# A change to a kernel

A Trainium2 kernel in Tile for eight cores. Each change is traced through the code before it is run; then its result is given, and at the end why.

## The inputs

From the reference program:

~~~python
kernel_name = 'mk_audio_tower_d1_tok_audfeat512_r4_32d3b5'
~~~

The reference program's inputs, by name, type and shape, before any split over the cores:

~~~text
x: bfloat16 [128, 256, 128]
L0_tok_W: bfloat16 [1, 128]
L0_tok_b: bfloat16 [1]
L0_attn_W_Q: bfloat16 [128, 128]
L0_attn_W_K: bfloat16 [128, 128]
L0_attn_W_V: bfloat16 [128, 128]
L0_attn_W_G: bfloat16 [128, 128]
L0_attn_W_O: bfloat16 [128, 128]
L0_attn_gn_weight: bfloat16 [128]
L0_attn_gn_bias: bfloat16 [128]
L0_ffn_Wg: bfloat16 [128, 8]
L0_ffn_W1: bfloat16 [8, 128, 512]
L0_ffn_b1: bfloat16 [8, 512]
L0_ffn_W2: bfloat16 [8, 512, 128]
L0_ffn_b2: bfloat16 [8, 128]
L0_ffn_ln_g: bfloat16 [128]
L0_ffn_ln_b: bfloat16 [128]
L0_ffn_out_g: bfloat16 [128]
L0_ffn_out_b: bfloat16 [128]
~~~

## The kernel

This version passes the check below.

~~~python
import heapq
import numpy as np
import ml_dtypes
from concourse import mybir
BF = mybir.dt.bfloat16
F32 = mybir.dt.float32
U32 = mybir.dt.uint32
I32 = mybir.dt.int32
ACT = mybir.ActivationFunctionType
OP = mybir.AluOpType
EPS = 1e-5
G = 2
NB = 16
NBG = NB // G
TG = 512 // G
TI = TG // 128
NBLK = 2 * NBG
PREP = 0.9
LEAD = 5
def input_shard_spec():
    return {"x": (("core_a", "core_b", "hbm"), None, None)}
class Plan:
    def __init__(self):
        self.free = {}
        self.now = 0.0
        self.lag = 0.0
        self.local = {}
        self.heap = []
        self.count = 0
    def op(self, eng, dur):
        nominal = self.local.get(eng, self.now)
        start = max(nominal, self.free.get(eng, 0.0))
        self.local[eng] = nominal + dur
        self.free[eng] = start + dur
        if eng != "P":
            self.lag = max(self.lag, start - nominal)
    def launch(self, t, gen, bias=0.0):
        heapq.heappush(self.heap, (t + bias, self.count, t, bias, gen))
        self.count += 1
    def run(self):
        while self.heap:
            _, k, t, bias, gen = heapq.heappop(self.heap)
            self.now, self.lag, self.local = t, 0.0, {}
            try:
                t = t + next(gen)
            except StopIteration:
                continue
            t += self.lag
            heapq.heappush(self.heap, (t + bias, k, t, bias, gen))
class Engine:
    def __init__(self, eng, key, plan):
        self.eng, self.key, self.plan = eng, key, plan
    def __getattr__(self, name):
        fn = getattr(self.eng, name)
        def call(*args, **kw):
            out = kw["out"] if "out" in kw else args[0]
            n = int(np.prod(out.shape[1:]))
            if self.key == "T":
                dur = 0.005 if "tile_position" in kw and out.shape[0] == 32 else 0.0007 * n + 0.01
            elif self.key == "S":
                dur = 0.055 + 0.00083 * n
            elif self.key == "V":
                dur = 0.066 + 0.00105 * n
            else:
                dur = 0.66 if kw.get("op") == OP.pow else 0.4
            self.plan.op(self.key, dur)
            return fn(*args, **kw)
        return call
def _consts():
    p = np.arange(128)
    ident = np.eye(128, dtype=np.float32)
    g16 = np.where((p[:, None] // 16) == np.arange(8)[None, :], 1.0 / 16, 0.0)
    gam = 1.0 - np.exp2(-5.0 - np.arange(8))
    t = np.arange(32)
    d = t[None, :] - t[:, None]
    decay = np.stack([np.where(d >= 0, np.exp(d * np.log(gm)), 0.0) * 0.25 for gm in gam], axis=1)
    decay = np.tile(decay.reshape(32, 256), (4, 1))
    dmask = np.zeros((128, NBLK), np.float32)
    rowoff = np.zeros((128, 1), np.float32)
    for i in range(NBLK):
        r = 32 * (i % 4) + i // 4
        dmask[r, i] = 1.0
        rowoff[r] = 128.0 * (i % 2)
    c1 = np.concatenate([ident, dmask, g16], axis=1).astype(ml_dtypes.bfloat16)
    bmask = ((p[:, None] // 32) % 2 == np.arange(2)[None, :]).astype(np.float32)
    iot = np.stack([2.0 * p, 2.0 * p + 1], axis=1)
    e8 = np.tile(np.arange(8)[None, :], (128, 1))
    cf = np.concatenate([iot, rowoff, np.full((128, 1), EPS), e8, np.full((128, 16), -0.5),
                         np.full((128, 4), 0.5), bmask], axis=1).astype(np.float32)
    return c1, cf, decay.astype(np.float32)
def kernel(tc, ins, outs):
    nc = tc.nc
    Y = nc.sync
    plan = Plan()
    V, S, P, T = nc.vector, nc.scalar, nc.gpsimd, nc.tensor
    x, out = ins["x"], outs[0]
    c1n, cfn, dcn = _consts()
    c1d = nc.inline_tensor(c1n, name="c1d")
    dcd = nc.inline_tensor(dcn, name="dcd")
    cfd = nc.inline_tensor(cfn, name="cfd")
    with tc.sbuf_pool(name="w", bufs=1) as wp, tc.sbuf_pool(name="s", bufs=1) as sp, \
            tc.psum_pool(name="ps", bufs=1) as pp:
        turn = [0, 0]
        def bank(k, shape, dt, name):
            return pp.tile(shape, dt, name=name, offset=2048 * k)
        def single(g, shape, dt, name):
            turn[g] += 1
            return bank(2 * g + turn[g] % 2, shape, dt, name)
        def double(k, shape, dt, name):
            return bank(4 + 2 * (k % 2), shape, dt, name)
        xs = wp.tile([128, NB, 2, 128], BF, name="xs")
        c1 = wp.tile([128, c1n.shape[1]], BF, name="c1")
        decay = wp.tile([128, 8, 32], F32, name="decay")
        cf = wp.tile([128, cfn.shape[1]], F32, name="cf")
        wz = wp.tile([128, 63], BF, name="wz")
        onesb = wp.tile([128, 128], BF, name="onesb")
        wkqg = wp.tile([128, 5, 128], BF, name="wkqg")
        wvi = wp.tile([128, 2, 128], BF, name="wvi")
        vz = [wp.tile([128, TI, 2, 4, 64], BF, name=f"vz{g}") for g in range(G)]
        onesrow = wp.tile([1, 512], BF, name="onesrow")
        o128 = wp.tile([1, 128], BF, name="o128")
        V.memset(onesb[:], 1.0)
        V.memset(wz[:], 0.0)
        V.memset(wkqg[:, 0:4, :], 0.0)
        for g in range(G):
            V.memset(vz[g][:], 0.0)
        V.memset(onesrow[:], 1.0)
        V.memset(o128[:], 1.0 / 128)
        vec = wp.tile([128, 4], BF, name="vec")
        col = lambda n: ins[n].rearrange("(d o) -> d o", o=1)
        wqkvg = wp.tile([128, 4, 128], BF, name="wqkvg")
        w1 = wp.tile([128, 8, 512], BF, name="w1")
        b1 = wp.tile([1, 4096], BF, name="b1")
        gnb = wp.tile([1, 128], BF, name="gnb")
        wg = wp.tile([128, 8], BF, name="wg")
        b2 = wp.tile([8, 128], BF, name="b2")
        wo0 = wp.tile([128, 128], BF, name="wo0")
        ogb = wp.tile([128, 2, 128], BF, name="ogb")
        w2 = wp.tile([128, 8, 4, 128], BF, name="w2")
        def load_x(q):
            Y.dma_start(out=xs[:, 4 * q:4 * q + 4, :, :].rearrange("p b r d -> p b (r d)"),
                        in_=x[4 * q:4 * q + 4].rearrange("b (p r) d -> p b (r d)", r=2))
        def load_w1(q):
            Y.dma_start(out=w1[:, 2 * q:2 * q + 2, :], in_=ins["L0_ffn_W1"][2 * q:2 * q + 2].rearrange("e d h -> d e h"))
        def load_w(eng, i):
            eng.dma_start(out=wqkvg[:, i, :], in_=ins["L0_attn_W_" + "KQVG"[i]][:, :])
        S.dma_start(out=c1[:], in_=c1d[:, :])
        load_x(0)
        load_x(1)
        S.dma_start(out=wz[:, 31:32], in_=ins["L0_tok_W"].rearrange("o d -> d o"))
        P.dma_start(out=vec[:, 0:1], in_=col("L0_ffn_ln_g"))
        load_w(Y, 2)
        S.dma_start(out=cf[:], in_=cfd[:, :])
        S.preload_act_table(ACT.Gelu_apprx_tanh)
        P.dma_start(out=vec[:, 1:2], in_=col("L0_ffn_ln_b"))
        load_w(Y, 1)
        load_w(P, 0)
        load_w1(0)
        P.dma_start(out=b1[:], in_=ins["L0_ffn_b1"].rearrange("(o e) h -> o (e h)", o=1))
        load_w1(1)
        load_w(P, 3)
        load_x(2)
        P.dma_start(out=vec[:, 2:3], in_=col("L0_attn_gn_weight"))
        load_x(3)
        P.dma_start(out=decay[:].rearrange("p h t -> p (h t)"), in_=dcd[:, :])
        Y.dma_start(out=wo0[:], in_=ins["L0_attn_W_O"][:, :])
        P.dma_start(out=gnb[:], in_=ins["L0_attn_gn_bias"].rearrange("(o d) -> o d", o=1))
        load_w1(2)
        load_w1(3)
        Y.dma_start(out=wg[:], in_=ins["L0_ffn_Wg"][:, :])
        Y.dma_start(out=b2[:], in_=ins["L0_ffn_b2"][:, :])
        Y.dma_start(out=ogb[:, 0, :], in_=ins["L0_ffn_out_g"].rearrange("(o d) -> o d", o=1).broadcast_to([128, 128]))
        Y.dma_start(out=ogb[:, 1, :], in_=ins["L0_ffn_out_b"].rearrange("(o d) -> o d", o=1).broadcast_to([128, 128]))
        for q in range(2):
            Y.dma_start(out=w2[:, 4 * q:4 * q + 4].rearrange("p e c d -> p e (c d)"),
                        in_=ins["L0_ffn_W2"][4 * q:4 * q + 4].rearrange("e (p c) d -> p e (c d)", c=4))
        identb, dmask, g16 = c1[:, 0:128], c1[:, 128:128 + NBLK], c1[:, 128 + NBLK:136 + NBLK]
        iot, rowoff, epsc, e8, mh, ph, bmask = (cf[:, 0:2], cf[:, 2:3], cf[:, 3:4], cf[:, 4:12], cf[:, 12:28], cf[:, 28:32],
                                                cf[:, 32:34])
        identf = wp.tile([128, 128], F32, name="identf")
        jcb = wp.tile([128, 128], BF, name="jcb")
        vecf = wp.tile([128, 4], F32, name="vecf")
        mm = wp.tile([128, 128], BF, name="mm")
        lnb128 = wp.tile([128, 1], F32, name="lnb128")
        wgf = wp.tile([128, 8], F32, name="wgf")
        wo = wp.tile([128, 128], BF, name="wo")
        w1p = wp.tile([128, 8, 512], BF, name="w1p")
        lng, lnb, gnw = (vecf[:, i:i + 1] for i in range(3))
        st = [dict() for _ in range(G)]
        def prep_a():
            V.tensor_scalar(out=jcb[:], in0=identb, scalar1=-1.0 / 128, scalar2=None, op0=OP.add)
            P.tensor_copy(out=wvi[:, 1, :], in_=identb)
            P.tensor_copy(out=identf[:], in_=identb)
            yield 2.4
            V.tensor_copy(out=vecf[:, 0:2], in_=vec[:, 0:2])
            V.tensor_scalar(out=lnb128[:], in0=lnb, scalar1=1.0 / 128, scalar2=None, op0=OP.mult)
            V.tensor_scalar(out=mm[:], in0=jcb[:], scalar1=lng, scalar2=lnb128[:], op0=OP.mult, op1=OP.add)
            yield 5.0
            P.tensor_copy(out=vecf[:, 2:3], in_=vec[:, 2:3])
            P.tensor_scalar(out=wo[:], in0=wo0[:], scalar1=0.5, scalar2=None, op0=OP.mult)
            yield 5.0
            P.tensor_copy(out=wgf[:], in_=wg[:])
        def centre():
            ps = bank(2, [128, 3, 128], F32, "wps")
            T.matmul(ps[:].rearrange("p a b -> p (a b)"), lhsT=jcb[:], rhs=wqkvg[:, 0:3].rearrange("p a b -> p (a b)"), start=True, stop=True)
            yield 0.6
            vs = wp.tile([128, 8], F32, name="vs")
            vc = wp.tile([128, 128], F32, name="vc")
            S.copy(out=vc[:], in_=ps[:, 2, :])
            yield 0.35
            V.tensor_reduce(out=vs[:], in_=vc[:].rearrange("p (h k) -> p h k", k=16), axis=mybir.AxisListType.X, op=OP.add)
            pr2 = lambda a: a.rearrange("p (g r k) -> p g r k", r=2, k=32)
            for r in range(2):
                S.copy(out=pr2(wkqg[:, 2 + r, :])[:, :, r, :], in_=pr2(ps[:, 1, :])[:, :, r, :])
            pr = lambda a: a.rearrange("p (h e k) -> p h e k", e=2, k=16)
            for e in range(2):
                S.copy(out=pr(wkqg[:, e, :])[:, :, e, :], in_=pr(ps[:, 0, :])[:, :, e, :])
            yield 0.35
            V.scalar_tensor_tensor(out=wvi[:, 0, :].rearrange("p (h k) -> p h k", k=16),
                                   in0=vs[:].unsqueeze(2).broadcast_to([128, 8, 16]), scalar=-1.0 / 16,
                                   in1=vc[:].rearrange("p (h k) -> p h k", k=16), op0=OP.mult, op1=OP.add)
        def warm(n):
            ps = bank(7, [128, 512], F32, "warm")
            for _ in range(n):
                T.matmul(ps[:].rearrange("p (a b) -> p a b", a=4), lhsT=onesb[:], rhs=onesb[:].unsqueeze(1).broadcast_to([128, 4, 128]), start=True, stop=True)
            yield 0.1
        def centre_gate():
            ps = bank(3, [128, 128], F32, "wpg")
            T.matmul(ps[:], lhsT=jcb[:], rhs=wqkvg[:, 3, :], start=True, stop=True)
            yield 0.4
            S.copy(out=wkqg[:, 4, :], in_=ps[:])
        def prep_w1(es, k):
            for e in es:
                ps = bank(k + e % 2, [128, 512], F32, "w1ps")
                T.matmul(ps[:], lhsT=mm[:], rhs=w1[:, e, :], start=True, stop=False)
                T.matmul(ps[:], lhsT=o128[:], rhs=b1[:, 512 * e:512 * e + 512], start=False, stop=True)
                yield PREP
                S.copy(out=w1p[:, e, :], in_=ps[:])
        def front(g):
            t, b0, s = str(g), g * NBG, st[g]
            sb = lambda shape, dt, name: sp.tile(shape, dt, name=name + t)
            xT = sb([128, NBG, 2, 128], BF, "xT")
            for q in range(2):
                dst = xT[:, 4 * q:4 * q + 4].rearrange("p b r t -> p (b r t)")
                tp = [bank((2 * q if g == 0 else (2, 6)[q]) + k, [128, 512], BF, "tp") for k in range(2)]
                for bl in range(4):
                    for r in range(2):
                        c = (bl % 2 * 2 + r) * 128
                        T.transpose(tp[bl // 2][:, c:c + 128], xs[:, b0 + 4 * q + bl, r, :], identb)
                if q == 0:
                    yield 1.0
                V.tensor_copy(out=dst[:, 0:512], in_=tp[0][:])
                S.copy(out=dst[:, 512:1024], in_=tp[1][:])
            yield 1.0
            sc = single(g, [128, 128], F32, "sc")
            for i in range(NBLK):
                bl, half = i // 2, i % 2
                j, k = i % 4, i // 4
                T.matmul(sc[32 * j:32 * j + 32, :].rearrange("p (t r) -> p r t", r=2), lhsT=wz[:, 31 - k:63 - k],
                         rhs=xT[:, bl, :, 64 * half:64 * half + 64],
                         start=(k == 0), stop=(k == NBLK // 4 - 1), tile_position=(0, 32 * j))
                if i == 7:
                    yield 0.8
            yield 0.5
            if g == 0:
                launch(0.0, prep_w1(range(0, 3), 6))
                launch(1.3, centre())
                launch(2.2, centre_gate())
            m = sb([128, 2, 8], F32, "m")
            idx = sb([128, 2, 8], U32, "idx")
            mr = sb([128, 128], F32, "mr")
            V.max(out=m[:, 0, :], in_=sc[:])
            yield 0.33
            V.match_replace(out=mr[:], in_to_replace=m[:, 0, :], in_values=sc[:], imm_value=-3.0e38)
            yield 0.2
            V.max_index(out=idx[:, 0, :], in_max=m[:, 0, :], in_values=sc[:])
            V.max(out=m[:, 1, :], in_=mr[:])
            yield 0.53
            V.max_index(out=idx[:, 1, :], in_max=m[:, 1, :], in_values=mr[:])
            yield 0.33
            ir = sb([128, NBLK, 16], BF, "ir")
            V.scalar_tensor_tensor(out=ir[:], in0=idx[:].rearrange("p a b -> p (a b)").unsqueeze(1).broadcast_to([128, NBLK, 16]),
                                   scalar=rowoff, in1=dmask.unsqueeze(2).broadcast_to([128, NBLK, 16]), op0=OP.add, op1=OP.mult)
            yield 0.55
            ib = single(g, [128, NBLK * 16], F32, "ib")
            T.matmul(ib[:], lhsT=onesb[:], rhs=ir[:].rearrange("p i j -> p (i j)"), start=True, stop=True)
            yield 0.4
            ibs = sb([128, NBLK * 16], BF, "ibs")
            S.copy(out=ibs[:], in_=ib[:])
            yield 0.42
            oh = sb([128, 2, NBG, 32], BF, "oh")
            for r in range(2):
                V.tensor_scalar(out=oh[:, r].rearrange("p b j -> p (b j)"), in0=ibs[:], scalar1=iot[:, r:r + 1], scalar2=None, op0=OP.is_equal)
            yield 0.55
            hp = single(g, [128, TG], F32, "hp")
            for b in range(NBG):
                for r in range(2):
                    T.matmul(hp[:, 32 * b:32 * b + 32], lhsT=xs[:, b0 + b, r, :], rhs=oh[:, r, b, :], start=(r == 0), stop=(r == 1))
            yield 0.65
            hT = sb([128, TG], BF, "hT")
            S.copy(out=hT[:], in_=hp[:])
            yield 0.45
            hv = []
            for i in range(TI):
                hv.append(single(g, [128, 2, 128], F32, f"hv{i}"))
                T.matmul(hv[i][:].rearrange("p a b -> p (a b)"), lhsT=hT[:, 128 * i:128 * i + 128],
                         rhs=wvi[:].rearrange("p a b -> p (a b)"), start=True, stop=True)
            kq = double(g, [128, 4, TG], F32, "kq")
            for i in (2, 3, 0, 1):
                T.matmul(kq[:, i, :], lhsT=wkqg[:, i, :], rhs=hT[:], start=True, stop=True)
            if g == 0:
                launch(0.0, prep_w1(range(3, 4), 6))
            yield 0.45
            s6 = sb([128, TI, 6], F32, "s6a")
            mv = sb([128, TI, 2], F32, "mva")
            for i in range(TI):
                V.bn_stats(out=s6[:, i, :], in_=hv[i][:, 1, :])
            yield 0.4
            for i in range(TI):
                V.bn_aggr(out=mv[:, i, :], in_=s6[:, i, :])
            kE = sb([128, 2, TG], BF, "kE")
            qT = sb([128, 2, TG], BF, "qT")
            S.copy(out=qT[:], in_=kq[:, 2:4, :])
            S.copy(out=kE[:], in_=kq[:, 0:2, :])
            yield 0.3
            ve = sb([128, TI], F32, "ve")
            r2 = sb([128, TI], F32, "r2")
            rs = sb([128, TI], F32, "rs")
            er = sb([128, TI], F32, "er")
            r2m = sb([128, TI, 2], F32, "r2m")
            V.tensor_scalar(out=ve[:], in0=mv[:, :, 1], scalar1=EPS, scalar2=None, op0=OP.add)
            yield 0.2
            P.tensor_tensor(out=rs[:], in0=ve[:], in1=mh[:, 0:TI], op=OP.pow)
            P.tensor_scalar(out=er[:], in0=ve[:], scalar1=EPS, scalar2=None, op0=OP.mult)
            V.reciprocal(out=r2[:], in_=ve[:])
            yield 0.2
            V.tensor_tensor(out=r2m[:], in0=r2[:].unsqueeze(2).broadcast_to([128, TI, 2]), in1=bmask.unsqueeze(1).broadcast_to([128, TI, 2]), op=OP.mult)
            yield 0.2
            for i in range(TI):
                src = hv[i][:, 0, :].rearrange("p (h e k) -> p h e k", e=2, k=16)
                dst = [vz[g][:, i, r].rearrange("p h (x k) -> p h x k", k=16)[:, :, ::3, :] for r in range(2)]
                for r in range(2):
                    if i == 0:
                        V.tensor_scalar(out=dst[r], in0=src, scalar1=r2m[:, i, r:r + 1], scalar2=None, op0=OP.mult)
                    else:
                        S.activation(out=dst[r], in_=src, func=ACT.Copy, scale=r2m[:, i, r:r + 1])
            pm = sb([128, 2, TI, 2, 2, 32], BF, "pm")
            s_ = double(g, [128, 2, 512], F32, "s_")
            for i in range(TI):
                for r in range(2):
                    for e in range(2):
                        for bl in range(4):
                            for gg in range(2):
                                b, c = 4 * i + bl, 32 * (4 * i + 2 * r + e)
                                T.matmul(s_[32 * bl:32 * bl + 32, gg, c:c + 32], lhsT=kE[64 * gg:64 * gg + 64, e, 32 * b:32 * b + 32],
                                         rhs=qT[64 * gg:64 * gg + 64, r, 32 * b:32 * b + 32], start=True, stop=True,
                                         tile_position=(64 * gg, 32 * bl))
            yield 0.6
            for i in range(TI):
                V.tensor_tensor(out=pm[:, :, i].rearrange("p g r e t -> p g (r e t)"), in0=s_[:, :, 128 * i:128 * i + 128],
                                in1=decay[:].rearrange("p (g h) t -> p g (h t)", g=2), op=OP.mult)
            xa = sb([128, TI, 128], BF, "xa")
            for i in range(TI):
                S.activation(out=xa[:, i, :], in_=hv[i][:, 1, :], func=ACT.Copy, scale=rs[:, i:i + 1])
            yield 0.85
            rp = double(g, [128, 2, 512], F32, "rp")
            for i in range(TI):
                for bp in range(2):
                    for e in range(2):
                        for hp_ in range(4):
                            for g2 in range(2):
                                c = 32 * (2 * i + bp)
                                T.matmul(rp[32 * hp_:32 * hp_ + 32, g2, c:c + 32], lhsT=vz[g][64 * g2:64 * g2 + 64, i, bp, hp_, 32 * e:32 * e + 32],
                                         rhs=pm[64 * g2:64 * g2 + 64, hp_ // 2, i, hp_ % 2, e, :], start=(e == 0), stop=(e == 1),
                                         tile_position=(64 * g2, 32 * hp_))
            R = single(g, [128, TG], BF, "R")
            for i in range(TI):
                T.transpose(R[:, 128 * i:128 * i + 128], xa[:, i, :], identb)
            yield 0.55
            rpv = rp[:, :, 0:128].rearrange("p g (i x) -> p i g x", i=TI)
            shp = lambda a: a.rearrange("p (i g x) -> p i g x", i=TI, g=2)
            sq = sb([128, TG], BF, "sq")
            S.activation(out=shp(sq[:]), in_=rpv, func=ACT.Square)
            yield 0.45
            rgb = single(g, [128, 512], F32, "rgb")
            vr = rgb[:, TG:TG + TI * 8].rearrange("p (i h) -> p i h", i=TI)
            for i in range(TI):
                T.matmul(vr[:, i, :], lhsT=sq[:, 128 * i:128 * i + 128], rhs=g16, start=True, stop=True)
            xaT = sb([128, TG], BF, "xaT")
            S.copy(out=xaT[:], in_=R[:])
            yield 0.35
            vre = sb([128, TI, 8], F32, "vre")
            rgt = sb([128, TI, 8], F32, "rgt")
            ta = sb([128, TI, 8], F32, "ta")
            rc = sb([128, TG], F32, "rc")
            V.tensor_tensor(out=vre[:], in0=vr, in1=er[:].unsqueeze(2).broadcast_to([128, TI, 8]), op=OP.add)
            yield 0.2
            V.tensor_scalar(out=rgt[:].bitcast(I32), in0=vre[:].bitcast(I32), scalar1=-0.5, scalar2=1597463007.0, op0=OP.mult, op1=OP.add)
            gp = single(g, [128, TG], F32, "gp")
            T.matmul(gp[:], lhsT=wkqg[:, 4, :], rhs=xaT[:], start=True, stop=False)
            T.matmul(gp[:], lhsT=gnb[:], rhs=onesrow[:, :TG], start=False, stop=False)
            yield 0.2
            if g == 0:
                launch(0.0, prep_w1(range(4, 5), 6))
            for k in range(2):
                V.tensor_tensor(out=ta[:], in0=rgt[:], in1=rgt[:], op=OP.mult)
                yield 0.21
                V.scalar_tensor_tensor(out=ta[:], in0=ta[:], scalar=-0.5, in1=vre[:], op0=OP.mult, op1=OP.mult)
                yield 0.21
                V.scalar_tensor_tensor(out=rgt[:], in0=ta[:], scalar=1.5, in1=rgt[:], op0=OP.add, op1=OP.mult)
                yield 0.21
            rgx = sb([128, TI, 8, 16], BF, "rgx")
            V.tensor_copy(out=rgx[:], in_=rgt[:].unsqueeze(3).broadcast_to([128, TI, 8, 16]))
            V.tensor_scalar(out=shp(rc[:]), in0=rpv, scalar1=gnw, scalar2=None, op0=OP.mult)
            yield 0.35
            for i in range(TI):
                T.matmul(rgb[:, 128 * i:128 * i + 128], lhsT=rgx[:, i].rearrange("p h k -> p (h k)"), rhs=identb, start=True, stop=True)
            yield 0.4
            nrm = sb([128, TG], BF, "nrm")
            V.tensor_tensor(out=nrm[:], in0=rgb[:, 0:TG], in1=rc[:], op=OP.mult)
            s["free"] = True
            yield 0.5
            T.matmul(gp[:], lhsT=identb, rhs=nrm[:], start=False, stop=True)
            yield 0.4
            th = sb([128, TG], F32, "th")
            S.activation(out=th[:], in_=gp[:], func=ACT.Tanh, scale=0.5)
            yield 0.42
            sil = sb([128, TG], BF, "sil")
            V.scalar_tensor_tensor(out=sil[:], in0=th[:], scalar=1.0, in1=gp[:], op0=OP.add, op1=OP.mult)
            h2 = single(g, [128, TI, 128], F32, "h2")
            yield 0.5
            for i in range(TI):
                T.matmul(h2[:, i, :], lhsT=sil[:, i::TI], rhs=wo[:], start=True, stop=False)
                T.matmul(h2[:, i, :], lhsT=hT[:, i::TI], rhs=identb, start=False, stop=True)
            if g == 0:
                launch(0.0, prep_w1(range(5, 8), 4))
            yield 0.6
            s6 = sb([128, TI, 6], F32, "s6b")
            mv2 = sb([128, TI, 2], F32, "mvb")
            for i in range(TI):
                V.bn_stats(out=s6[:, i, :], in_=h2[:, i, :])
            yield 0.4
            for i in range(TI):
                V.bn_aggr(out=mv2[:, i, :], in_=s6[:, i, :])
            yield 0.3
            v2 = sb([128, TI], F32, "v2")
            rz = sb([128, TI], F32, "rz")
            q = sb([128, TI], F32, "q")
            rho = sb([128, TI], F32, "rho")
            V.tensor_scalar(out=v2[:], in0=mv2[:, :, 1], scalar1=1.0 + EPS, scalar2=EPS * EPS, op0=OP.mult, op1=OP.add)
            yield 0.2
            P.tensor_tensor(out=rz[:], in0=v2[:], in1=mh[:, 0:TI], op=OP.pow)
            V.tensor_scalar(out=q[:], in0=mv2[:, :, 1], scalar1=EPS, scalar2=None, op0=OP.add)
            h2b = sb([128, TI, 128], F32, "h2b")
            V.tensor_tensor(out=h2b[:], in0=h2[:], in1=ogb[:, 1, :].unsqueeze(1).broadcast_to([128, TI, 128]), op=OP.add)
            V.reciprocal(out=q[:], in_=q[:])
            yield 0.9
            z = sb([128, TI, 128], F32, "z")
            zp = single(g, [128, TG], F32, "zp")
            for i in range(TI):
                V.tensor_scalar(out=z[:, i, :], in0=h2[:, i, :], scalar1=mv2[:, i, 0:1], scalar2=rz[:, i:i + 1], op0=OP.subtract, op1=OP.mult)
                yield 0.35
                T.transpose(zp[:, 128 * i:128 * i + 128], z[:, i, :], identf)
            yield 0.5
            zT = sb([128, TG], BF, "zT")
            S.activation(out=zT[:], in_=zp[:], func=ACT.Copy, bias=1.0)
            s["zT"] = zT
            yield 0.3
            xnT = sb([128, TG], F32, "xnT")
            V.tensor_scalar(out=xnT[:], in0=zp[:], scalar1=lng, scalar2=lnb, op0=OP.mult, op1=OP.add)
            V.tensor_tensor(out=q[:], in0=q[:], in1=v2[:], op=OP.mult)
            P.tensor_tensor(out=rho[:], in0=q[:], in1=ph[:, 0:TI], op=OP.pow)
            acc = sb([128, TI, 128], F32, "acc")
            for i in range(TI):
                P.tensor_scalar(out=acc[:, i, :], in0=z[:, i, :], scalar1=rho[:, i:i + 1], scalar2=None, op0=OP.mult)
            yield 0.6
            lp = single(g, [128, TI, 8], F32, "lp")
            for i in range(TI):
                T.matmul(lp[:, i, :], lhsT=xnT[:, 128 * i:128 * i + 128], rhs=wgf[:], start=True, stop=True)
            yield 0.6
            mx = sb([128, TI, 8], F32, "mx")
            mi = sb([128, TI, 8], U32, "mi")
            for i in range(TI):
                V.max(out=mx[:, i, :], in_=lp[:, i, :])
            yield 0.29
            dl = sb([128, TI, 2], F32, "dl")
            V.tensor_tensor(out=dl[:], in0=mx[:, :, 0:2], in1=mx[:, :, 0:2][:, :, ::-1], op=OP.subtract)
            for i in range(TI):
                V.max_index(out=mi[:, i, :], in_max=mx[:, i, :], in_values=lp[:, i, :])
            yield 0.2
            cn = sb([128, TI, 2], F32, "cn")
            S.activation(out=cn[:], in_=dl[:], func=ACT.Tanh, scale=0.5)
            ee = sb([128, TI, 2, 8], F32, "ee")
            cw = sb([128, TI, 8], F32, "cw")
            cq = sb([128, TI, 2], F32, "cq")
            for k in range(2):
                V.tensor_tensor(out=ee[:, :, k, :], in0=e8.unsqueeze(1).broadcast_to([128, TI, 8]),
                                in1=mi[:, :, k:k + 1].broadcast_to([128, TI, 8]), op=OP.is_equal)
            yield 0.3
            V.tensor_scalar(out=cq[:], in0=cn[:], scalar1=0.5, scalar2=0.5, op0=OP.mult, op1=OP.add)
            yield 0.2
            V.tensor_tensor(out=ee[:], in0=ee[:], in1=cq[:].unsqueeze(3).broadcast_to([128, TI, 2, 8]), op=OP.mult)
            yield 0.25
            V.tensor_tensor(out=cw[:], in0=ee[:, :, 0, :], in1=ee[:, :, 1, :], op=OP.add)
            s.update(cw=cw, acc=acc, h2b=h2b)
            yield 0.3
            cp = single(g, [8, TG], F32, "cp")
            for i in range(TI):
                T.transpose(cp[:, 128 * i:128 * i + 128], cw[:, i, :], identf)
            yield 0.5
            cT = sb([8, TG], BF, "cT")
            V.tensor_copy(out=cT[:], in_=cp[:])
            yield 0.5
            bp_ = single(g, [128, TI, 128], F32, "bp")
            for i in range(TI):
                T.matmul(bp_[:, i, :], lhsT=cT[:, 128 * i:128 * i + 128], rhs=b2[:], start=True, stop=True)
            yield 0.45
            V.tensor_tensor(out=acc[:], in0=acc[:], in1=bp_[:], op=OP.add)
            s["bias"] = True
        items = [(g, e) for g in range(G) for e in range(8)]
        hbs = {}
        def moe_up():
            for k, (g, e) in enumerate(items):
                while "zT" not in st[g] or k - LEAD > len(hbs_done):
                    yield 0.1
                hb = hbs[k] = sp.tile([128, 4, TG], BF, name="hb", tag="hb", bufs=LEAD + 2)
                ps = double(k, [128, 4, TG], F32, "hps")
                for c in range(4):
                    T.matmul(ps[:, c, :], lhsT=w1p[:, e, c::4], rhs=st[g]["zT"][:], start=True, stop=True)
                yield 0.7
                S.activation(out=hb[:], in_=ps[:], func=ACT.Gelu_apprx_tanh)
                yield 0.3
        hbs_done = []
        def moe_down():
            for k, (g, e) in enumerate(items):
                s = st[g]
                while "cw" not in s or len(hbs) < min(k + 3, 16):
                    yield 0.1
                op_ = single(0, [128, TI, 128], F32, "op")
                for i in range(TI):
                    for c in range(4):
                        T.matmul(op_[:, i, :], lhsT=hbs[k][:, c, 128 * i:128 * i + 128], rhs=w2[:, e, c, :], start=(c == 0), stop=(c == 3))
                hbs_done.append(k)
                yield 0.75
                for i in range(TI):
                    V.scalar_tensor_tensor(out=s["acc"][:, i, :], in0=op_[:, i, :], scalar=s["cw"][:, i, e:e + 1], in1=s["acc"][:, i, :], op0=OP.mult, op1=OP.add)
                if e == 7:
                    s["done"] = True
                yield 0.3
        def finish(g):
            s = st[g]
            while "done" not in s or "bias" not in s:
                yield 0.1
            t = str(g)
            acc, h2b = s["acc"], s["h2b"]
            s6 = sp.tile([128, TI, 6], F32, name="s6c" + t)
            mv3 = sp.tile([128, TI, 2], F32, name="mvc" + t)
            for i in range(TI):
                V.bn_stats(out=s6[:, i, :], in_=acc[:, i, :])
            yield 0.5
            for i in range(TI):
                V.bn_aggr(out=mv3[:, i, :], in_=s6[:, i, :])
            yield 0.5
            r3 = sp.tile([128, TI], F32, name="r3" + t)
            if g == G - 1:
                S.activation(out=r3[:], in_=mv3[:, :, 1], func=ACT.Abs_reciprocal_sqrt, bias=epsc, scale=1.0)
            else:
                V.tensor_scalar(out=r3[:], in0=mv3[:, :, 1], scalar1=EPS, scalar2=None, op0=OP.add)
                P.tensor_tensor(out=r3[:], in0=r3[:], in1=mh[:, 0:TI], op=OP.pow)
            u = sp.tile([128, TI, 128], F32, name="u" + t)
            o = sp.tile([128, TI, 128], BF, name="o" + t)
            for i in range(TI):
                V.scalar_tensor_tensor(out=u[:, i, :], in0=acc[:, i, :], scalar=mv3[:, i, 0:1], in1=ogb[:, 0, :], op0=OP.subtract, op1=OP.mult)
                yield 0.5
            yield 0.5
            for i in range(TI):
                V.scalar_tensor_tensor(out=o[:, i, :], in0=u[:, i, :], scalar=r3[:, i:i + 1], in1=h2b[:, i, :], op0=OP.mult, op1=OP.add)
                yield 0.5
            s["o"] = o
        V, S, P, T = Engine(V, "V", plan), Engine(S, "S", plan), Engine(P, "P", plan), Engine(T, "T", plan)
        def launch(dt, gen, bias=0.0):
            plan.launch(plan.now + dt, gen, bias)
        launch(9.0, warm(6))
        launch(11.5, prep_a())
        launch(11.6, front(0))
        launch(18.9, front(1), 0.15)
        launch(17.6, moe_up(), 0.2)
        launch(17.6, moe_down(), 0.25)
        launch(30.0, finish(0), 0.4)
        launch(30.0, finish(1))
        engines = {mybir.EngineType.PE, mybir.EngineType.DVE, mybir.EngineType.Activation, mybir.EngineType.Pool}
        with tc.manual_schedule(engines=engines):
            plan.run()
        ev = [wp.tile([128, 8, TI * 128], BF, name=f"every{g}") for g in range(G)]
        orow = out.rearrange("b t d -> (b t) d").rearrange("(r g p i) d -> g p r (i d)", r=8, g=G, p=128)
        with tc.collective(replica_groups=[list(range(8))], shared_outs=[e[:] for e in ev], sems=G) as cc:
            sems = cc.sems
            for g in range(G):
                cc.remote_dma_broadcast_einops(ev[g][:], st[g]["o"][:].rearrange("p i d -> p (i d)"), remote_sem=sems[g], repeat="R p f -> S p R f")
            for g in range(G):
                cc.wait_inc(sems[g], 16, acquire=[ev[g][:]])
                Y.dma_start(out=orow[g], in_=ev[g][:])
~~~

## The check

Each version is built for the chip and then run in the instruction-level simulator with its race detector on. The run must end, and the outputs must be finite and agree with the reference within bounds. A version can fail by a data race, a semaphore race, a deadlock, NaN or inf, wrong values, a read of memory that it has not written, or a refusal by the build. The simulator fills memory that was never written with NaN and refuses most reads of bytes that still belong to an earlier tile. Tile gives a tile its slot at its first write; tiles of one tag take their slots in the order in which the code first writes them, while other ready work may be reordered; a deadlock over slots is found when the kernel is built. The race detector takes semaphore waits and drains, with what follows from them, as order. Queue order serves between TensorE's matmuls and transposes, except in the row-tile case below; on another engine it does not order a compute instruction's write after an earlier compute instruction's read, whatever the distance. It also counts as data races, when nothing orders them, two engines on one PSUM bank and 32-partition quadrant, reads included; two matmuls from different row tiles of one tiling mode into one bank and quadrant; and two Pool instructions in which different Q7 cores both read or both write the same 16 partitions, the cores being counted from each operand's start partition. A wait on an engine's compute instruction covers its earlier compute instructions. Most reads of SBUF or PSUM bytes last written under another tensor's name are refused, padding included.

## Change 1, to the kernel above

~~~diff
--- before.py
+++ after.py
@@ -229,18 +229,24 @@
             T.matmul(ps[:], lhsT=jcb[:], rhs=wqkvg[:, 3, :], start=True, stop=True)
             yield 0.4
             S.copy(out=wkqg[:, 4, :], in_=ps[:])
+        folded = set()
         def prep_w1(es, k):
             for e in es:
                 ps = bank(k + e % 2, [128, 512], F32, "w1ps")
                 T.matmul(ps[:], lhsT=mm[:], rhs=w1[:, e, :], start=True, stop=False)
                 T.matmul(ps[:], lhsT=o128[:], rhs=b1[:, 512 * e:512 * e + 512], start=False, stop=True)
                 yield PREP
+                while e >= 2 and "ibs" not in st[0]:
+                    yield 0.1
                 S.copy(out=w1p[:, e, :], in_=ps[:])
+                folded.add(e)
         def front(g):
             t, b0, s = str(g), g * NBG, st[g]
             sb = lambda shape, dt, name: sp.tile(shape, dt, name=name + t)
             xT = sb([128, NBG, 2, 128], BF, "xT")
             for q in range(2):
+                while g == 1 and q == 1 and "hT" not in st[0]:
+                    yield 0.1
                 dst = xT[:, 4 * q:4 * q + 4].rearrange("p b r t -> p (b r t)")
                 tp = [bank((2 * q if g == 0 else (2, 6)[q]) + k, [128, 512], BF, "tp") for k in range(2)]
                 for bl in range(4):
@@ -287,6 +293,7 @@
             yield 0.4
             ibs = sb([128, NBLK * 16], BF, "ibs")
             S.copy(out=ibs[:], in_=ib[:])
+            s["ibs"] = ibs
             yield 0.42
             oh = sb([128, 2, NBG, 32], BF, "oh")
             for r in range(2):
@@ -299,15 +306,16 @@
             yield 0.65
             hT = sb([128, TG], BF, "hT")
             S.copy(out=hT[:], in_=hp[:])
+            s["hT"] = hT
             yield 0.45
             hv = []
             for i in range(TI):
                 hv.append(single(g, [128, 2, 128], F32, f"hv{i}"))
                 T.matmul(hv[i][:].rearrange("p a b -> p (a b)"), lhsT=hT[:, 128 * i:128 * i + 128],
                          rhs=wvi[:].rearrange("p a b -> p (a b)"), start=True, stop=True)
-            kq = double(g, [128, 4, TG], F32, "kq")
-            for i in (2, 3, 0, 1):
-                T.matmul(kq[:, i, :], lhsT=wkqg[:, i, :], rhs=hT[:], start=True, stop=True)
+            qk = [bank(4 + 2 * g + i, [128, 2, TG], F32, "qk") for i in range(2)]
+            for i in range(4):
+                T.matmul(qk[i // 2][:, i % 2, :], lhsT=wkqg[:, (i + 2) % 4, :], rhs=hT[:], start=True, stop=True)
             if g == 0:
                 launch(0.0, prep_w1(range(3, 4), 6))
             yield 0.45
@@ -320,8 +328,8 @@
                 V.bn_aggr(out=mv[:, i, :], in_=s6[:, i, :])
             kE = sb([128, 2, TG], BF, "kE")
             qT = sb([128, 2, TG], BF, "qT")
-            S.copy(out=qT[:], in_=kq[:, 2:4, :])
-            S.copy(out=kE[:], in_=kq[:, 0:2, :])
+            S.copy(out=qT[:], in_=qk[0][:])
+            S.copy(out=kE[:], in_=qk[1][:])
             yield 0.3
             ve = sb([128, TI], F32, "ve")
             r2 = sb([128, TI], F32, "r2")
@@ -521,10 +529,10 @@
         hbs = {}
         def moe_up():
             for k, (g, e) in enumerate(items):
-                while "zT" not in st[g] or k - LEAD > len(hbs_done):
+                while "zT" not in st[g] or e not in folded or k - LEAD > len(hbs_done):
                     yield 0.1
                 hb = hbs[k] = sp.tile([128, 4, TG], BF, name="hb", tag="hb", bufs=LEAD + 2)
-                ps = double(k, [128, 4, TG], F32, "hps")
+                ps = double(k if "free" in st[1] else 0, [128, 4, TG], F32, "hps")
                 for c in range(4):
                     T.matmul(ps[:, c, :], lhsT=w1p[:, e, c::4], rhs=st[g]["zT"][:], start=True, stop=True)
                 yield 0.7
@@ -583,7 +591,7 @@
         launch(9.0, warm(6))
         launch(11.5, prep_a())
         launch(11.6, front(0))
-        launch(18.9, front(1), 0.15)
+        launch(18.3, front(1), 0.4)
         launch(17.6, moe_up(), 0.2)
         launch(17.6, moe_down(), 0.25)
         launch(30.0, finish(0), 0.4)
~~~

### Trace

1. Hunks in order.
 - `prep_w1`: new set `folded`; copies for e >= 2 poll until `"ibs" in st[0]`. PSUM bank k + e % 2 is held for the poll.
 - `front`: g=1 polls for `st[0]["hT"]` before its second transpose batch (banks 6, 7).
 - `s["ibs"]` and `s["hT"]` are published after their copies are issued.
 - `kq` (two banks, one tile) becomes `qk[0]`, `qk[1]`, one bank each, at 4+2g and 5+2g; qT and kE read them.
 - `moe_up` also waits for `e in folded`, and stays on banks 4-5 until `"free" in st[1]`.
 - `front(1)` launches at 18.3 with bias 0.4, not 18.9 with 0.15.

2. Operands of the split. `[128, 2, TG]` F32 is 2·256·4 = 2048 B, exactly one bank. i=0,1 use weights 2,3 into `qk[0]`; i=2,3 use weights (4%4)=0 and 1 into `qk[1]`. qT formerly read slots 2:4 and kE 0:2, so the contents match. Each matmul is start and stop at once, so the second start clearing the bank's bits loses nothing: the Trainium skill's PSUM page says only bits are cleared, not data. Closed.

3. The real question is emission order. PSUM tiles sit at fixed offsets, so a tile must not be first written while an older tile of that bank has reads still to be issued that depend on that write or on work queued behind it. The Plan must be run by hand. T costs: 512 columns .368, 256 .189, 128 .0996. S: 512 .48, 256 .267. V: 256 .335, 512 .604.

4. Start. `front(0)` runs at 11.6, 12.6, 13.6, 14.4, 14.9. At 14.9 it launches prep(0..2), `centre` at 16.2 and `centre_gate` at 17.1. prep e=0: bank 6, copied 15.8. e=1: bank 7, copied 16.7. e=2: bank 6, matmuls at 16.7 with lag .116, back at 17.716, where it polls. `ib` runs at 16.84 behind T busy to 17.552, lag .712, so `ibs` is issued at 17.952. The poll at 18.016 sees it and copies e=2. Bank 6 is closed there, and `ibs` does not depend on e=2, so the poll ends.

5. Does the earlier `front(1)` collide with `centre` in banks 2, 3? `wps` (bank 2) has its last reads at 17.53; `wpg` (bank 3) is copied at 18.142. `front(1)` has heap key 18.3 + .4 = 18.7, so its transposes into banks 2, 3 are issued after both. The bias closes it.

6. Banks 6, 7 against prep e=3. `hp` runs at 18.93 (lag .164) and `hT` is issued at 19.747. `front(1)` pops at key 19.7, finds no hT after its q=0 copies, and pops again at 19.8. It then writes tp in banks 6, 7 and reads both in the same step, since only q == 0 yields between. prep e=3 (bank 7) is launched by `front(0)` at 20.23, later. The e=2 tile closed at 18.016. So tp lies wholly between them.

7. `front(0)` then issues hv and qk (banks 4, 5) at 20.23 and copies qk at 21.262. `s_` takes 4-5 at 22.162 and is read at 22.924. `rp` takes 4-5 at 23.874, after those reads. e=3 copies at 22.447. In order.

8. prep e=4 (bank 6) against `front(1)`'s qk in 6, 7. The launch falls at 25.842 after V lag .218; its copy is at 26.742. `front(1)` steps (keys): sc 21.45 with lag 1.24, 23.48, max 23.98, ir 25.38, ib 26.26 with lag .72, ibs 27.38, oh 28.04, hp 29.14, hT 29.79, qk 30.24. So qk comes 3.5 after e=4 closed.

9. prep e=5..7 (banks 5, 4, 5) against the first `hps`, which needs both 4 and 5. This is the tight one. `front(0)`: Newton loop ends 27.102, then 27.452, 27.852, 28.352, 28.752, 29.172, h2 at 29.672, launching prep.
 - e=5: T lag .398, copied at 30.970. rp's last read, `rc`, was issued at 27.102.
 - `front(1)`'s hv and qk at key 30.24 fill T to 31.942, so e=6 has lag .972 and copies at 32.842.
 - e=7 matmuls issue at 32.842 with S lag about .16; its copy is at about 33.90.
 - zT: 30.272, 30.672, 30.972, 31.172, 32.072, 32.422 (T lag .257), 33.029. There the second transpose queues behind e=7 on T, busy to 33.579, lag .55, so zT is published at about 34.08.
 `moe_up` cannot write `hps` before 34.08, and e=7's copy is issued at 33.90. The margin is about .18, but the order holds in the model, and the model is deterministic. It closes on `"zT" not in st[g]`.

10. `hps` against `front(1)` in banks 6, 7. k odd formerly went to 6 regardless. Now bank 6 is taken only once `"free" in st[1]`, which is set after `nrm`; rp's last read, `rc`, is two steps earlier. `front(1)` uses no bank 4-5 tile, and prep(5..7) is finished. `moe_up` is one generator that issues each gelu before the next `hps`, so repeated use of banks 4-5 is sequential. Closed.

11. `moe_down` shares `single(0)` with cp and bp. A clash needs two allocations while one tile is open. ops are .75 + .3 apart; cp to bp is 1.0 plus lag. If op waits L on T, a cp issued after it waits behind op's eight matmuls, so bp comes after op's read. lp's reads precede cw. No clash, whatever the new phase.

12. Polls that could spin for ever. `moe_up` needs folded e: preps 0..7 end without needing `moe_up`. `moe_down` k needs k+3 entries in `hbs`, while `moe_up` may reach done + 5. k=8 waits for st[1]'s zT, which `front(1)` produces independently. hb slot k reuses k-7, and done >= k-5 by then, so its matmuls are issued. No endless loop.

13. Races. Emission order is a topological order, and Tile derives the semaphores from tile accesses. The copy of `qk[0]` while TensorE writes `qk[1]` touches different banks; the PSUM page says different banks run clean. No Pool instruction, DMA or collective line changes. Reads of `w1p`, `wkqg` and `wvi` all follow their emitted writes (folded, 17.53 and 17.88).

14. Weighing. No fault was found; every bank handover has its older reads issued first. The riskiest new access is the first `hps` in banks 4-5 after prep e=7, closed by the zp transpose queuing behind e=7 before zT is published. A slip in the hand timing there could show as a deadlock over slots. Forecast: the version should pass.

Verdict before the run: it passes the check (chance of passing: 86 in 100).

### Result

The version passed the check.

## Why change 1 passed

A near version deadlocked:

~~~text
concourse.bass_interp.DeadlockException: Deadlock detected!
Tile hps_843 (needed by I-844, InstMatmult from kernel.py::67) is waiting for a slot of tag 'offset=12288 bytes=4096 bufs=1 align_bytes=32' of pool 'ps' (bufs=1); all of that tag's slots are held by rp_771.
If the tiles on a line above must be live at the same time, raise bufs= for their tag or give some of them another tag.
If tiles on the same bytes must be live at the same time, give one of them other bytes, for example with offset= or a larger ring window.
Core 0, ins I-845, InstMatmult from kernel.py::67 deadlocked waiting for instruction I-844, InstMatmult from kernel.py::67 to start in instruction I-845
[cut]
~~~

From that version to this one:

~~~diff
--- before.py
+++ after.py
@@ -230,4 +230,5 @@
             yield 0.4
             S.copy(out=wkqg[:, 4, :], in_=ps[:])
+        folded = set()
         def prep_w1(es, k):
             for e in es:
@@ -239,4 +240,5 @@
                     yield 0.1
                 S.copy(out=w1p[:, e, :], in_=ps[:])
+                folded.add(e)
         def front(g):
             t, b0, s = str(g), g * NBG, st[g]
@@ -315,4 +317,6 @@
             for i in range(4):
                 T.matmul(qk[i // 2][:, i % 2, :], lhsT=wkqg[:, (i + 2) % 4, :], rhs=hT[:], start=True, stop=True)
+            if g == 0:
+                launch(0.0, prep_w1(range(3, 4), 6))
             yield 0.45
             s6 = sb([128, TI, 6], F32, "s6a")
@@ -526,8 +530,8 @@
         def moe_up():
             for k, (g, e) in enumerate(items):
-                while "zT" not in st[g] or k - LEAD > len(hbs_done):
+                while "zT" not in st[g] or e not in folded or k - LEAD > len(hbs_done):
                     yield 0.1
                 hb = hbs[k] = sp.tile([128, 4, TG], BF, name="hb", tag="hb", bufs=LEAD + 2)
-                ps = double(k, [128, 4, TG], F32, "hps")
+                ps = double(k if "free" in st[1] else 0, [128, 4, TG], F32, "hps")
                 for c in range(4):
                     T.matmul(ps[:, c, :], lhsT=w1p[:, e, c::4], rhs=st[g]["zT"][:], start=True, stop=True)
~~~

PSUM tiles here sit at fixed byte offsets, and `tc.manual_schedule` is handed the order that `plan.run()` produces. A tile therefore must not be first written while an older tile on its bytes still has reads to be issued that depend on that write or come behind work that does.

The easiest place to break this is bank 6. `double(k, ...)` sends every odd `hps` to offset 2048·6 = 12288, 4096 bytes. In `front(1)`, `s_` and `rp` occupy the same bytes. By the printed yields, at least .55+.45+.35+.2+.2+6·.21 = 3.01 passes from writing `rp` to issuing `rc`, its last read. `moe_up` advances about .7+.3 per item, so an odd item can easily fall inside that span.

The near version's message shows exactly this: `hps_843` waits for the slot `offset=12288 bytes=4096`, held by `rp_771`. Likely the later read of `rp` comes behind the blocked matmul, which closes the cycle.

Of the lines that differ, the one that prevents it is `double(k if "free" in st[1] else 0, ...)`; the `folded` wait and the launch for e=3 do not test whether `rp` has been read. `s["free"] = True` is set with `nrm`, two steps after `rc`, so bank 6 is entered only once every read of `rp` has been issued. Until then all `hps` share banks 4-5, which `front(1)` does not use and `moe_up` fills one item at a time. The slot rule comes from the message and the stated check, the offsets from the code.

On a chip. No chip run of this version is shown, and a pass in the simulator leaves that open.

The trace in hindsight. Step 10 decided it: it named bank 6, `rp`, `rc` and the `"free"` gate, which is the fault the near version shows. The two-step gap from `rc` to `"free"` recounts correctly.

Step 13 is false in one detail: "Reads of `w1p`, `wkqg` and `wvi` all follow their emitted writes (folded, 17.53 and 17.88)". Slots 0 to 3 of `wkqg` are written at 17.53, but slot 4 is written by `centre_gate` at 18.142, as step 5 itself has it. Its read in `gp` is still later.

Step 5 gives a wrong reason in "The bias closes it". The launch time 18.3 alone already falls after 18.142, so banks 2 and 3 would be handed over in order without the bias.

The other clock values recount. Step 14 called the `hps` handover after prep e=7 the riskiest; 34.08 against 33.90 holds, and the pass settles that doubt. The slot that failed nearby was bank 6.

To carry over. When a producer alternates between fixed PSUM offsets that another stage also uses, compare the span from that stage's write to its last issued read with the producer's period, and find the flag, set after that read, that gates the shared offset.
